# A change to a kernel

A Trainium2 kernel in raw Bass. Each change is traced through the code before it is run; then its result is given, and at the end why.

## The inputs

From the reference program:

~~~python
kernel_name = 'mk_recurrent_d1_jaxref_r2_ae2d22'
~~~

The reference program's inputs, by name, type and shape:

~~~text
L0_attn_x: float32 [4, 1024, 1024]
L0_attn_wq: float32 [1024, 1024]
L0_attn_wk: float32 [256, 1024]
L0_attn_wv: float32 [256, 1024]
L0_attn_wo: float32 [1024, 1024]
L0_ffn_in_gamma: float32 [1024]
L0_ffn_in_beta: float32 [1024]
L0_ffn_agg_w: float32 [1024, 1024]
L0_ffn_agg_b: float32 [1024]
L0_ffn_pn_gamma: float32 [1024]
L0_ffn_pn_beta: float32 [1024]
L0_ffn_d1_w: float32 [1024, 4096]
L0_ffn_d1_b: float32 [4096]
L0_ffn_d2_w: float32 [4096, 1024]
L0_ffn_d2_b: float32 [1024]
L0_ffn_bc_w: float32 [1024, 1024]
L0_ffn_bc_b: float32 [1024]
L0_ffn_gate_w: float32 [1024, 1024]
L0_ffn_gate_b: float32 [1024]
L0_ffn_out_gamma: float32 [1024]
L0_ffn_out_beta: float32 [1024]
~~~

## The kernel

This version passes the check below. Parts that the changes do not touch are left out, as marked.

~~~python
from contextlib import ExitStack
import numpy as np
import concourse.bass as bass
from concourse import mybir
F32 = mybir.dt.float32
F32R = mybir.dt.float32r
BF16 = mybir.dt.bfloat16
ALU = mybir.AluOpType
ACT = mybir.ActivationFunctionType
AX = mybir.AxisListType
P = 128
B, T, D = 4, 1024, 1024
H, KV, HD = 32, 8, 32
# ... lines 14 to 18 left out
HALF = T // 2
EO = HD // 2
PAIRS = H // 8
GROUPS = B * KV
# ... lines 23 to 97 left out
SQUARE = 32
SPREAD = HALF // SQUARE
A0 = 6
def build_kernel(nc, x, wqT, wkT, wvT, woT, in_g, in_b, agg_w, agg_b, pn_g, pn_b, d1_w, d1_b, d2_w, d2_b,
# ... lines 102 to 107 left out
    v_d = dram("v_scratch", (GROUPS, P, NT, HD), F32)
    y_d = dram("y_scratch", (1 + GROUPS, P, T), F32)
# ... lines 110 to 133 left out
def project_phase(nc, x, wqT, wkT, wvT, in_g, in_b, rope_c, rope_s, xt_d, q_d, k_d, v_d,
# ... lines 135 to 139 left out
    with ExitStack() as ctx:
        def sb(name, shape, dt):
            return ctx.enter_context(nc.sbuf_tensor(name, shape, dt))
        def ps(name, shape, dt):
            return ctx.enter_context(nc.psum_tensor(name, shape, dt))
        def sem(name):
            return ctx.enter_context(nc.semaphore(name))
# ... lines 147 to 316 left out
        def _(dve):
            for w, v in ((r_out, 1), (xt_out[0], 1), (xt_out[1], 1), (v_out, 1), (r2_done, 1),
                         (mul_done, 2), (vo_done, 2)):
                dve.sem_inc(w, v)
            def statistics(m):
# ... lines 322 to 327 left out
                dve.sem_inc(issue, 1)
# ... lines 329 to 333 left out
            def normalise(m):
                dve.wait_ge(rstd_done, m + 1)
                for t in range(4):
                    nc.vector.tensor_scalar(xin[:, t, :], xin[:, t, :], mv[:, t, 0:1], rstd[:, t:t + 1],
                                            ALU.subtract, ALU.mult).then_inc(xn_done, 1)
# ... lines 339 to 342 left out
            def last_tokens():
# ... lines 344 to 349 left out
                for k, eps in enumerate((EPS_X, EPS_F)):
# ... lines 351 to 356 left out
                    link(nc.vector.tensor_scalar(xl, xl, lmv[:, 0:1], lrs, ALU.subtract, ALU.mult))
                dve.wait_ge(gb_in, 32)
                link(nc.vector.tensor_tensor(xl, xl, gl, ALU.mult))
                nc.vector.tensor_tensor(xl, xl, bl, ALU.add).then_inc(xl_done, 1)
            statistics(0)
            normalise(0)
# ... lines 363 to 369 left out
            def turn(b, final):
                for half in range(2):
                    n = 2 * b + half
                    tok = slice(half * HALF, (half + 1) * HALF)
                    for q in range(NP):
                        if q == 1 and not (final and half):
                            normalise(n + 1)
# ... lines 377 to 381 left out
                        for o, e, s in ((0, 0, 0), (1, 0, 1), (2, 1, 1), (3, 1, 0)):
                            last = nc.vector.tensor_tensor(rt[:, o, :], bank[:, e, :], cs[:, s, tok], ALU.mult)
# ... lines 384 to 394 left out
                    for t in range(4):
                        for k in x_tiles(NP + t, final and half):
                            rest_x(n + 1, 1 - half, k)
            with dve.Fori(0, B - 1) as b:
                turn(b, False)
            turn(B - 1, True)
        @block.tensor
        def _(pe):
            def transpose_x(m, k, first=False):
                if k == 0:
                    pe.wait_ge(xn_done, 4 * m + 4)
                if not (first and k < 2):
                    pe.wait_ge(x2_done, KT * m + k - 1)
                for t in range(4):
                    last = nc.tensor.transpose(tr[k % 2][:, t * P:(t + 1) * P], xin[:, t, k * P:(k + 1) * P], ident[:])
                last.then_inc(tr_done, 1)
            def product(out, lhs, rhs):
                parts = [(0, 0), (0, 1), (1, 0)]
                for k in range(KT):
                    for a, c in parts:
                        last = nc.tensor.matmul(out, lhs[a](k), rhs[c](k), start=(k == 0 and (a, c) == (0, 0)),
                                                stop=(k == KT - 1 and (a, c) == (1, 0)))
                return last
            ws = (w1, w2)
            pe.wait_ge(const_ready, 8)
            for k in range(KT):
                transpose_x(0, k, first=True)
            pe.wait_ge(w2_done, KT)
            def turn(b, final):
                for half in range(2):
                    n = 2 * b + half
                    xs = [lambda k, p=p: xt[p][half][:, k, :] for p in range(2)]
                    pe.wait_ge(x2_done, KT * n + KT)
                    for q in range(NP):
                        bank = eo[(half + q) % 2]
                        pe.wait_ge(mul_done, NP * n + q + 1)
                        for e in range(2):
                            c0 = q * 256 + e * P
                            last = product(bank[:, e, :], [lambda k, w=w: w[:, k, c0:c0 + P] for w in ws], xs)
                            if e == 1:
                                last.then_inc(pair_done, 1)
                            for k in x_tiles(q, final and half)[e:e + 1]:
                                transpose_x(n + 1, k)
                        if q == 3 and final and half:
                            pe.wait_ge(xl_done, 1)
                            for k in range(KT):
                                last = nc.tensor.transpose(tr[0][:, k * B:(k + 1) * B], xl[:, k * P:(k + 1) * P], ident[0:B, 0:B])
                            last.then_inc(xlt_full, 1)
                    for t in range(4):
                        pe.wait_ge(vo_done, 4 * n + t + 1)
                        last = product(pv[t % 2][:, 0:KV * HD],
                                       [lambda k, p=p: xt[p][half][:, k, t * P:(t + 1) * P] for p in range(2)],
                                       [lambda k, w=w: w[:, k, QK + 256:WN] for w in ws])
                        last.then_inc(v_done, 1)
                        for k in x_tiles(NP + t, final and half):
                            transpose_x(n + 1, k)
            with pe.Fori(0, B - 1) as b:
                turn(b, False)
            turn(B - 1, True)
X_TR = [[], [], [0, 1], [2, 3], [4, 5], [6], [7], [], []]
def x_tiles(step, last_block):
    return [] if last_block else X_TR[step]
def attention_phase(nc, agg_w, agg_b, pn_g, pn_b, d1_w, d1_b, d2_w, d2_b, bc_b, pick,
                    q_d, k_d, v_d, y_d, ident, ident16, mask_q, mask_k, mhalf, bcast, xlt,
                    gate_w, xt_d, wch, xa, qs0, ks):
    QR = 3 * HD
    with ExitStack() as ctx:
        def sb(name, shape, dt):
            return ctx.enter_context(nc.sbuf_tensor(name, shape, dt))
        def ps(name, shape, dt):
            return ctx.enter_context(nc.psum_tensor(name, shape, dt))
        def sem(name):
            return ctx.enter_context(nc.semaphore(name))
        qs = [qs0, sb("qs1", [QR + 1, 2, REP, HALF], F32R)]
        vs = [sb(f"vs{i}", [P, NT, HD], F32) for i in range(2)]
        pr = [sb(f"pr{i}", [P, REP, PROB_W[i]], F32) for i in range(2)]
        acc = sb("acc", [P, REP, HALF], F32)
        acc0 = sb("acc0", [P, REP, HALF - P], F32)
        ones = sb("ones", [P, HD], F32)
        mx = [sb(f"mx{i}", [P, 2, REP, 4], F32) for i in range(2)]
# ... lines 475 to 481 stand in the diff
        hpre = sb("hpre", [P, KT, B], F32)
        b1c = sb("b1c", [P, KT], F32)
        t_in = sb("t_in", [P, KT, 32], F32)
        h_in = sb("h_in", [P, KT, 32], F32)
        th32 = sb("th", [P, KT, 32], F32)
        th = th32[:, :, 0:B]
        cen = sb("cen", [P, KT, B], F32)
        sq = sb("sq", [P, KT, B], F32)
        s1 = sb("s1", [P, B], F32)
        s2 = sb("s2", [P, B], F32)
        ve = sb("f_ve", [P, B], F32)
        rs = sb("f_rs", [P, B], F32)
        onesd = sb("onesd", [P, P], F32)
        fvec = sb("fvec", [P, 4, KT], F32)
        fbias = sb("fbias", [P, HALF], F32)
        picks = pr[0][:, 0, 0:2 * B * P]
        mxp = [ps(f"mxp{i}", [P, 2 * HALF], F32) for i in range(2)]
        stp = [ps(f"stp{i}", [P, HALF], F32) for i in range(2)]
        yp = ps("yp", [P, HALF], F32)
        trp = ps("trp", [P, 512], F32)
        k_in = [sem(f"a_k_in{i}") for i in range(2)]
        q0_in = [sem(f"a_q0_in{i}") for i in range(2)]
        q1_in = [sem(f"a_q1_in{i}") for i in range(2)]
        v_in = [sem(f"a_v_in{i}") for i in range(2)]
# ... lines 506 to 512 stand in the diff
        pick_done, bcast_done = sem("a_pick"), sem("a_bcast")
        st_done, act_done, add_done, add0_done = sem("a_st"), sem("a_act"), sem("a_add"), sem("a_add0")
        mx_done, mx_free = sem("a_mx"), sem("a_mx_free")
        pv_done, ys_done = sem("a_pv"), sem("a_ys")
        tr_full, tr_free = sem("a_tr_full"), sem("a_tr_free")
        hp_done, h_done, t_done = sem("a_hp"), sem("a_h"), sem("a_t")
        ln_sum, ln_rs = sem("a_ln_sum"), sem("a_ln_rs")
        sq_done = sem("a_sq")
        x0_in = sem("a_x0_in")
        link_s = sem("a_link")
        block = ctx.enter_context(nc.Block())
        TR0 = 7
        TR_STEP = NT * TRN + 2
        def trb(s, c, par):
            return TR0 + s * TR_STEP + (2 * c + par) * TRN
        uses = [{"fa": 0, ("mt", 1): 1, "fb": 2, "ft": 3, ("ss", 1): 4, ("ss", 0): 5, ("mt", 0): 6},
                {"fa": 0, ("mt", 1): 1, "fb": 2, "ft": 3, ("ss", 1): 4, "l0": 5, ("ss", 0): 6, "l1": 7, ("mt", 0): 8},
                {"fa": 0, ("mt", 1): 1, "fb": 2, "ft": 3, ("ss", 1): 4, ("ss", 0): 5, "ga": 6, "gb": 7}]
        def turns(engine, turn):
            for s in range(STEPS):
                with engine.Fori(0, CH - 1) as c:
                    for par in range(2):
                        turn(s, c, par, uses[0])
                for par in range(2):
                    if s < STEPS - 1:
                        turn(s, CH - 1, par, uses[par])
                    else:
                        turn(s, CH - 1, par, uses[2 * par], 2 - par)
        def products(e, n):
            return NPV * n + PV_ORDER.index(e) + 2
        LAST = trb(STEPS - 1, CH - 1, 1) + len(uses[2])
        @block.sync
        def _(sp):
            def load_v(par, m):
                sp.dma_start(vs[par][:], v_d[bass.ds(m, 1)].rearrange("a p t d -> (a p) t d")).then_inc(v_in[par], 16)
            def load_w(burst, src):
                for kh in range(2):
                    sp.dma_start(wch[burst][:, 2 * kh:2 * kh + 2, :], src(kh * 512 + burst * 256)
                                 .rearrange("(k p) n -> p k n", p=P)).then_inc(w_in[burst], 16)
            def whole(w):
                return lambda r: w[r:r + 256, :]
            def d1_chunk(c):
                return lambda r: d1_w[r:r + 256, bass.ds(c * D, D)]
            def d2_chunk(c):
                return lambda r: d2_w[bass.ds(c * D + r, 256), :]
            def load_q(half, par, blk):
                done = (q0_in, q1_in)[half][par]
                for p0, part in ((0, 0), (HD, 0), (2 * HD, 1)):
                    sp.dma_start(f32(qs[par][p0:p0 + HD, half, :, :]),
                                 q_d[bass.ds(blk, 1), part].rearrange("a e (f g) t -> (a e f) g t", g=2 * REP)
                                 [:, par * REP:(par + 1) * REP, half * HALF:(half + 1) * HALF]).then_inc(done, 16)
            def load_k(par, m):
                for p0, np_, part in ((0, 2 * HD, slice(0, 2)), (2 * HD, HD, slice(0, 1))):
                    sp.dma_start(f32(ks[par][p0:p0 + np_]), k_d[bass.ds(m // KV, 1), part]
                                 .rearrange("a r e (f g) t -> (a r e f) g t", g=KV)[:, bass.ds(m % KV, 1), :]
                                 .rearrange("p g t -> p (g t)")).then_inc(k_in[par], 16)
            def move_mt(half, par):
                sp.dma_start(f32(qs[par][QR:QR + 1, half, :, :]).rearrange("a h t -> a (h t)"),
                             f32(mt[half][:])).then_inc(m_in[2 * half + par], 16)
            def store_y(half, slot):
                sp.dma_start(y_d[bass.ds(slot, 1), :, half * HALF:(half + 1) * HALF]
                             .rearrange("a p t -> (a p) t"), ys[half][:]).then_inc(y_out[half], 16)
            load_w(0, whole(agg_w))
            load_w(1, whole(agg_w))
            for r, v in enumerate((agg_b, pn_g, pn_b, d2_b)):
                sp.dma_start(fvec[:, r, :], v).then_inc(c_in, 16)
            sp.dma_start(b1c[:], d1_b[0]).then_inc(b1_in, 16)
            load_v(0, 0)
            sp.wait_ge(init, 1)
            for nb in range(2):
                for r in range(B):
                    sp.dma_start(fbias[64 * nb + r:64 * nb + r + 1, :], bc_b[:, nb * HALF:(nb + 1) * HALF]).then_inc(c_in, 16)
            sp.wait_ge(tr_full, 3)
            load_w(0, whole(d1_w[:, 0:D]))
            sp.wait_ge(tr_full, 4)
            load_w(1, whole(d1_w[:, 0:D]))
            sp.wait_ge(tr_free, 3)
            move_mt(0, 0)
            load_q(0, 1, 0)
            def turn(s, c, par, use, left=3):
                it = s * CH + c
                n = it * 2 + par
                nxt = 1 - par
                tb = trb(s, c, par)
                if left > 1:
                    sp.wait_ge(st_done, NST * n + 1)
                    load_k(nxt, n + 1)
                    load_q(1, nxt, it + par)
                    sp.wait_ge(pv_done, products((1, 7), n))
                    load_v(nxt, n + 1)
                sp.wait_ge(tr_free, tb + use[("mt", 1)] + 2)
                move_mt(1, par)
                cn = (c + par) % CH
                cw = (cn + CH * ((it + 1) // (STEPS * CH))) % (CH + 1)
                sp.wait_ge(tr_full, tb + use["fa"] + 1)
                load_w(0, d2_chunk(c) if par == 0 else d1_chunk(cw))
                if left > 2:
                    sp.wait_ge(st_done, NST * n + HALF_ST + 1)
                    load_q(0, par, it + 1)
                sp.wait_ge(tr_full, tb + use["fb"] + 1)
                load_w(1, d2_chunk(c) if par == 0 else d1_chunk(cw))
                if par == 1 and left > 1:
                    sp.wait_ge(hp_done, it + 1)
                    sp.dma_start(b1c[:], d1_b[bass.ds(cn, 1)].rearrange("a p k -> (a p) k")).then_inc(b1_in, 16)
                if left == 1:
                    sp.wait_ge(tr_full, tb + use[("ss", 0)] + 1)
                    sp.dma_start(picks, pick).then_inc(c_in, 16)
                    sp.wait_ge(tr_full, tb + use["ga"] + 1)
                    load_w(0, whole(gate_w))
                sp.wait_ge(yn_done, 2 * n + 3)
                store_y(1, n)
                if left == 1:
                    sp.wait_ge(tr_full, tb + use["gb"] + 1)
                    load_w(1, whole(gate_w))
                if left > 1:
                    sp.wait_ge(tr_free, tb + use[("mt", 0)] + 2)
                    move_mt(0, nxt)
                sp.wait_ge(yn_done, 2 * n + 4)
                store_y(0, n + 1)
            turns(sp, turn)
            sp.wait_ge(yn_done, 2 * GROUPS + 3)
            store_y(1, GROUPS)
            for half in range(2):
                sp.wait_ge(y_out[half], 16 * (GROUPS + half) + 1)
            for par in range(2):
                sp.wait_ge(v_in[par], 16 * (GROUPS // 2))
                sp.wait_ge(w_in[par], 32 * (GROUPS + 3))
                sp.wait_ge(k_in[par], 32 * (GROUPS // 2))
                sp.wait_ge(q0_in[par], 48 * (GROUPS // 2))
                sp.wait_ge(q1_in[par], 48 * (GROUPS // 2))
            sp.wait_ge(b1_in, 16 * (GROUPS // 2))
        @block.gpsimd
        def _(pool):
            nc.gpsimd.memset(fbias[:], 0.0).then_inc(init, 1)
            for t in (t_in, h_in, th32):
                nc.gpsimd.memset(t[:], 0.0).then_inc(init, 1)
            nc.gpsimd.memset(onesd[:], 1.0 / D).then_inc(init, 1)
            for i in range(2):
                pool.wait_ge(init, 5 + i)
                nc.gpsimd.memset(f32(ks[i][QR:QR + 1, :]), -1.0).then_inc(init, 1)
            pool.wait_ge(init, 7)
            nc.gpsimd.memset(vs[1][:], 1.0).then_inc(init, 1)
            nc.gpsimd.memset(ones[:], 1.0).then_inc(init, 1)
            nc.gpsimd.memset(acc[:], 1.0).then_inc(init_p, 1)
            nc.gpsimd.memset(pr[1][:, :, PROB_W[1] - 768:], 1.0).then_inc(init_p, 1)
            def ln_pool(k, tu):
                pool.wait_ge(tr_free, tu + 2)
                nc.gpsimd.tensor_tensor(rs[:], ve[:], mhalf[:], ALU.pow).then_inc(ln_rs, 1)
                nc.gpsimd.tensor_tensor(th, th, fvec[:, 3, :].unsqueeze(2).to_broadcast([P, KT, B]), ALU.add)
                pool.wait_ge(ln_rs, 3 * k + 1)
                nc.gpsimd.tensor_tensor(cen[:], cen[:], rs[:].unsqueeze(1).to_broadcast([P, KT, B]),
                                        ALU.mult).then_inc(ln_rs, 1)
                pool.wait_ge(ln_rs, 3 * k + 2)
                nc.gpsimd.tensor_tensor(cen[:], cen[:], fvec[:, 1, :].unsqueeze(2).to_broadcast([P, KT, B]),
                                        ALU.mult).then_inc(ln_rs, 1)
# ... lines 668 to 677 stand in the diff
                    pool.wait_ge(act_done, NST * n + LAST_UNIT[(1, j)] + 1 - NST + A0)
                    pool.wait_ge(add_done, NADD * n + k + 1)
                    nc.gpsimd.tensor_tensor(acc[:, :, c0:HALF], acc[:, :, c0:HALF], pr[1][:, :, at:at + HALF - c0],
                                            ALU.add).then_inc(add_done, 1)
            def turn(s, c, par, use, left=3):
                n = (s * CH + c) * 2 + par
                tb = trb(s, c, par)
                late_additions(n)
                pool.wait_ge(tr_full, tb)
                for j in (1, 2, 3):
                    at, c0 = prob_piece(0, j)
                    if j > 1:
                        pool.wait_ge(add0_done, 3 * n + j - 1)
                    pool.wait_ge(act_done, NST * n + LAST_UNIT[(0, j)] + 1 + A0)
                    other = pr[0][:, :, P:HALF] if j == 1 else acc0[:, :, c0 - P:HALF - P]
                    nc.gpsimd.tensor_tensor(acc0[:, :, c0 - P:HALF - P], other, pr[0][:, :, at:at + HALF - c0],
                                            ALU.add).then_inc(add0_done, 1)
                for j in (1, 2, 3, 4):
                    at = prob_piece(1, j)[0]
                    if j == 1:
                        pool.wait_ge(tr_full, tb + use[("ss", 1)] + 1)
                    else:
                        pool.wait_ge(add_done, NADD * n + 3 + j)
# ... lines 701 to 710 stand in the diff
            pool.wait_ge(init_p, 3)
# ... lines 712 to 718 stand in the diff
            def copy_burst(tu):
                act.wait_ge(tr_full, tu + 1)
                nc.scalar.activation(fsb[:], trp[:], ACT.Copy).then_inc(tr_free, 1)
            def max_rows(half, tu):
                act.wait_ge(tr_full, tu + 1)
                nc.scalar.activation(mt[half][:], trp[0:REP * 4, 0:P], ACT.Copy).then_inc(tr_free, 1)
            def copy_y(half, k, pieces):
                act.wait_ge(pv_done, pieces)
                act.wait_ge(y_out[half], 16 * k + 1)
                nc.scalar.activation(ys[half][:], yp[:], ACT.Copy).then_inc(ys_done, 1)
            def squares(tu):
                act.wait_ge(tr_free, tu + 2)
                nc.scalar.activation(sq[:], cen[:], ACT.Square).then_inc(sq_done, 1)
            max_rows(0, 1)
            copy_burst(2)
            squares(5)
            def turn(s, c, par, use, left=3):
                it = s * CH + c
                n = it * 2 + par
                tb = trb(s, c, par)
                for u, (half, j, i) in enumerate(ST):
                    act.wait_ge(st_done, NST * n + u + 2)
                    if u == 0:
                        act.wait_ge(tr_full, tb)
                    if u == HALF_ST:
                        act.wait_ge(pv_done, NPV * n + 1)
                        act.wait_ge(add_done, NADD * n + 1)
                    if u == LAST_UNIT[(1, 4)] + 1:
                        act.wait_ge(tr_full, tb + use[("ss", 1)] + 1)
                    at, c0 = prob_piece(half, j)
                    at += i * P - half * HALF - c0
                    nc.scalar.activation(pr[half][:, :, at:at + P], stp[u % 2][:].rearrange("p (h t) -> p h t", h=REP),
                                         ACT.Exp, scale=SCALE).then_inc(act_done, 1)
                    for e in ACT_PLAN[u]:
                        if e[0] == "fc":
                            copy_burst(tb + use["fa"])
                        elif e[0] == "cy":
                            copy_y(e[1], n, products((1, 7) if e[1] else (0, 3), n))
                        elif e[0] == "gc":
                            if "ga" in use:
                                copy_burst(tb + use["ga"])
                        elif e[0] == "mt":
                            if e not in use:
                                continue
                            if e[1] == 0:
                                act.wait_ge(m_in[par], (it + 1) * 16)
                            elif par == 1:
                                act.wait_ge(m_in[2], (it + 1) * 16)
                            else:
                                act.wait_ge(st_done, n * NST + 1)
                            max_rows(e[1], tb + use[e])
                        elif e[0] == "lc" and "l0" in use:
                            squares(tb + use["l0"])
                        elif e[0] == "ge" and par == 0:
                            act.wait_ge(hp_done, it + 1)
                            nc.scalar.activation(h_in[:, :, 0:B], hpre[:], ACT.Gelu).then_inc(h_done, 1)
            turns(act, turn)
            copy_y(1, GROUPS, products((1, 7), GROUPS))
        @block.vector
        def _(dve):
            links = {"n": 0}
            def link(ins, base):
                links["n"] += 1
                ins.then_inc(link_s, 1)
                dve.wait_ge(link_s, base + links["n"])
            def bc(ap, n):
                return ap.unsqueeze(2).to_broadcast([ap.shape[0], ap.shape[1], n])
            def rows(ap):
                return ap.unsqueeze(1).to_broadcast([P, KT, B])
            def layernorm_sum():
                nc.vector.tensor_reduce(s1[:], th.rearrange("p k r -> p r k"), AX.X, ALU.add).then_inc(ln_sum, 1)
            def layernorm_centre(tu):
                dve.wait_ge(tr_full, tu + 1)
                nc.vector.tensor_tensor(cen[:], th, rows(trp[:, 0:B]), ALU.subtract).then_inc(tr_free, 1)
            def layernorm_squares(k):
                dve.wait_ge(sq_done, k + 1)
                nc.vector.tensor_reduce(s2[:], sq[:].rearrange("p k r -> p r k"), AX.X, ALU.add).then_inc(ln_sum, 1)
            def layernorm_var(tu):
                dve.wait_ge(tr_full, tu + 1)
# ... lines 798 to 810 stand in the diff
                dve.sem_inc(issue_v, 1)
                w, step = (i + 1) * P, 2 * HALF // per
                c0 = P if i == 4 else 0
                for hh in range(per):
                    last = nc.vector.tensor_tensor_reduce(
                        out=bcast[:, k % 2, hh * step:hh * step + w], in0=mxp[k % 2][:, hh * step + c0:hh * step + c0 + w], in1=mask_q[:, T - w:T],
                        scale=1.0, scalar=3 * NEG, op0=ALU.add, op1=ALU.max, accum_out=mx[par][:, i // 4, h + hh, i % 4:i % 4 + 1])
                last.then_inc(mx_free, 1)
            def add_burst(tu):
                dve.wait_ge(tr_full, tu + 1)
                nc.vector.tensor_tensor(fsb[:], trp[:], fsb[:], ALU.add).then_inc(tr_free, 1)
            def four(ap):
                return ap.rearrange("p (n c) r -> p n c r", n=2)
            def chunk_out(tu, into, base, addend):
                dve.wait_ge(tr_full, tu + 1)
                v = trp[:].rearrange("p (c n k r) -> p n c r k", c=4, n=2, k=2)
                link(nc.vector.tensor_tensor(four(fr[:]), v[:, :, :, 0:B, 0], four(addend), ALU.add), base)
                return nc.vector.tensor_tensor(four(into), v[:, :, :, 0:B, 1], four(fr[:]), ALU.add)
            for w, v in ((st_done, 1), (pv_done, 1), (add_done, 1), (ys_done, 1), (k_in[0], 32), (q0_in[0], 48), (q1_in[0], 48), (tr_free, 2), (tr_full, 1), (act_done, A0),
                         (y_out[0], 1), (y_out[1], 1), (yn_done, 2)):
                dve.sem_inc(w, v)
            dve.wait_ge(init, 5)
            nc.vector.tensor_copy(t_in[:, :, 0:B], xlt[:]).then_inc(t_done, 1)
            steps = {8: 1, 10: 2, 12: 3, 14: 4}
            for k in range(MX_LATE + 1):
                step = steps.get(k)
                if step == 1:
                    add_burst(3)
                elif step == 2:
                    dve.wait_ge(c_in, 16 * 12)
                    chunk_out(4, th, 0, bc(fvec[:, 0, :], B)).then_inc(tr_free, 1)
                    dve.wait_ge(tr_free, 6)
                    layernorm_sum()
                elif step == 3:
                    layernorm_centre(5)
                    layernorm_squares(0)
                elif step == 4:
                    layernorm_var(6)
                if k < MX_LATE:
                    row_max(k, k, 0)
            BASE = links["n"]
            def turn(s, c, par, use, left=3):
                it = s * CH + c
                base = it * LINKS_TURN + s * LINKS_STEP + BASE
                if par == 0:
                    links["n"] = 0
                n = it * 2 + par
                tb = trb(s, c, par)
                for slot in PLAN:
                    for e in slot:
                        if e[0] == "mx":
                            ahead = e[1] < MX_LATE
                            if ahead and left == 1:
                                continue
                            row_max(e[1], (n + ahead) * NMX + e[1], 1 - par if ahead else par)
                        elif e[0] == "rc":
                            reciprocals(e[1], n, tb + use[("ss", e[1])])
                        elif e[0] == "fs":
                            add_burst(tb + use["fb"])
                        elif e[0] == "ft":
                            tu = tb + use["ft"]
                            if par == 0:
                                dve.wait_ge(b1_in, (it + 1) * 16)
                                chunk_out(tu, hpre[:], base, bc(b1c[:], B)).then_inc(tr_free, 1)
                                dve.wait_ge(tr_free, tu + 2)
                                dve.sem_inc(hp_done, 1)
                            else:
                                chunk_out(tu, th, base, th).then_inc(tr_free, 1)
                                dve.wait_ge(tr_free, tu + 2)
                                if left == 1:
                                    dve.sem_inc(t_done, 1)
                        elif e[0] == "pk" and left == 1:
                            dve.wait_ge(pick_done, e[1] + 1)
                            nc.vector.tensor_copy(bcast[:, e[1], :], mxp[e[1] % 2][:]).then_inc(bcast_done, 1)
                        elif e[0] == "gs" and "gb" in use:
                            add_burst(tb + use["gb"])
                            dve.wait_ge(tr_free, tb + use["gb"] + 2)
                            nc.vector.tensor_tensor(fsb[:], fsb[:], fbias[:], ALU.add).then_inc(t_done, 1)
                        elif e[0] == "ls" and "l0" in use:
                            layernorm_sum()
# ... lines 891 to 899 left out
            reciprocals(1, GROUPS, LAST)
        @block.tensor
        def _(pe):
# ... lines 903 to 919 left out
            def scores(u, count, par):
# ... lines 921 to 925 left out
                if i == j:
                    last = nc.tensor.matmul(bank, ident16[:], mask_k[:].unsqueeze(1).to_broadcast([P, REP, P]),
# ... lines 928 to 935 left out
            def prob_sums(half, tu):
                fill(tu)
                pieces = [(acc, 0, HALF)] if half == 1 else [(pr[0], 0, P), (acc0, P, HALF)]
                for src, c0, c1 in pieces:
                    for h in range(REP):
                        last = nc.tensor.matmul(trp[h * HD:(h + 1) * HD, c0:c1], ones[:], src[:, h, 0:c1 - c0],
                                                start=True, stop=True)
                last.then_inc(tr_full, 1)
            def last_sums(tu):
                fill(tu)
                for j in (4, 5, 6, 7):
                    at, c0 = prob_piece(1, j)
                    for h in range(REP):
                        src = acc[:, h, :] if j == 4 else pr[1][:, h, at:at + HALF - c0]
                        last = nc.tensor.matmul(trp[h * HD:(h + 1) * HD, c0:HALF], ones[:], src,
                                                start=(j == 4), stop=(j == 7))
                last.then_inc(tr_full, 1)
            def fill(tu):
                pe.wait_ge(tr_free, tu + 1)
            def max_transpose(half, tu, par):
                fill(tu)
                nc.tensor.transpose(trp[0:REP * 4, 0:P], mx[par][:, half, :, :].rearrange("p h i -> p (h i)"),
                                    ident[:]).then_inc(tr_full, 1)
            def burst(which, tu, src, calls, parts=(0, 1)):
                if parts[0] == 0:
                    fill(tu)
                    pe.wait_ge(w_in[which], calls)
                for kk in parts:
                    for nb in range(2):
                        for kh in range(2):
                            r = 32 * (2 * nb + kh)
                            last = nc.tensor.matmul(trp[r:r + 32, :], src[:, kh * 4 + which * 2 + kk, :],
# ... lines 968 to 971 left out
            def burst_transpose(tu):
                fill(tu)
                for cc in range(4):
                    last = nc.tensor.transpose(trp[:, cc * P:(cc + 1) * P], fsb[:, cc * P:(cc + 1) * P], ident[:])
                last.then_inc(tr_full, 1)
            def mean(tu, v, count):
                fill(tu)
                pe.wait_ge(ln_sum, count)
                nc.tensor.matmul(trp[:, 0:B], onesd[:], v[:], start=True, stop=True).then_inc(tr_full, 1)
# ... lines 981 to 1004 left out
            def turn(s, c, par, use, left=3):
# ... lines 1006 to 1008 left out
                for u in range(NST):
# ... lines 1010 to 1014 left out
                    for e in PLAN[u]:
                        if e[0] == "pv":
# ... lines 1017 to 1022 left out
                            if j == 0:
                                pe.wait_ge(ys_done, 2 * n + half + 2)
# ... lines 1025 to 1043 left out
                        elif e[0] == "ga" and "ga" in use:
                            pe.wait_ge(t_done, STEPS + 2)
                            burst(0, tb + use["ga"], th32, (GROUPS + 2) * 32)
                        elif e[0] == "gb" and "gb" in use:
                            burst(1, tb + use["gb"], th32, (GROUPS + 2) * 32)
                        elif e[0] == "pk" and left == 1:
                            b = e[1]
                            if b == 0:
                                pe.wait_ge(mx_free, GROUPS * NMX)
# ... lines 1053 to 1081 left out
            pe.wait_ge(act_done, GROUPS * NST + A0)
            values(1, 6, 1)
            values(1, 7, 1)
            pe.wait_ge(add_done, NADD * GROUPS + 1)
# ... lines 1086 to 1088 left out
def output_phase(nc, x, woT, gate_b, out_g, out_b, xt_d, y_d, mhalf, bcast, wch, xa, ya, o2_last, out):
    TILES = B * NT
    with ExitStack() as ctx:
        def sb(name, shape, dt):
            return ctx.enter_context(nc.sbuf_tensor(name, shape, dt))
        def ps(name, shape, dt):
            return ctx.enter_context(nc.psum_tensor(name, shape, dt))
        def sem(name):
            return ctx.enter_context(nc.semaphore(name))
# ... lines 1098 to 1147 left out
        def _(pool):
            def load_xa(nn):
                pool.sem_inc(issue, 1)
# ... lines 1151 to 1153 left out
            def load_ya(nn):
                pool.sem_inc(issue, 1)
# ... lines 1156 to 1190 left out
        def _(dve):
            for w, v in ((out_done[0], 1), (out_done[1], 1), (o_free, 2)):
                dve.sem_inc(w, v)
# ... lines 1194 to 1202 left out
            with dve.Fori(0, TILES // 2) as m:
                for par in range(2):
# ... lines 1205 to 1211 left out
                    def stats(src, eps, which):
# ... lines 1213 to 1215 left out
                        dve.sem_inc(issue_v, 1)
# ... lines 1217 to 1225 left out
                    link(nc.vector.tensor_scalar(A, X, mv[:, 0:1], rstd[:, 0:1], ALU.subtract, ALU.mult))
                    link(nc.vector.tensor_tensor(C, C, bcast[:, bass.ds(n // NT, 1), :]
                                                 .rearrange("p a d -> p (a d)"), ALU.mult))
                    link(nc.vector.tensor_tensor(A, A, C, ALU.add))
                    stats(A, EPS_F, 1)
                    link(nc.vector.tensor_scalar(A, A, mv[:, 0:1], rstd[:, 1:2], ALU.subtract, ALU.mult))
                    link(nc.vector.tensor_tensor(A, A, vecs[1], ALU.mult))
# ... lines 1233 to 1236 left out
                    link(nc.vector.tensor_tensor(A, A, C, ALU.mult))
                    nc.vector.tensor_tensor(A, op[par][:], A, ALU.mult).then_inc(o_free, 1)
# ... lines 1239 to 1315 left out
~~~

## The check

Each version is built for the chip and then run in the instruction-level simulator with its race detector on. The run must end, and the outputs must be finite and agree with the reference within bounds. A version can fail by a data race, a semaphore race, a deadlock, NaN or inf, wrong values, a read of memory that it has not written, or a refusal by the build. The simulator fills memory that was never written with NaN and refuses most reads of bytes that still belong to an earlier tile. The race detector takes semaphore waits and drains, with what follows from them, as order. Queue order serves between TensorE's matmuls and transposes, except in the row-tile case below; on another engine it does not order a compute instruction's write after an earlier compute instruction's read, whatever the distance. It also counts as data races, when nothing orders them, two engines on one PSUM bank and 32-partition quadrant, reads included; two matmuls from different row tiles of one tiling mode into one bank and quadrant; and two Pool instructions in which different Q7 cores both read or both write the same 16 partitions, the cores being counted from each operand's start partition. A wait on an engine's compute instruction covers its earlier compute instructions. Most reads of SBUF or PSUM bytes last written under another tensor's name are refused, padding included.

## Change 1, to the kernel above

~~~diff
--- before.py
+++ after.py
@@ -475,7 +475,6 @@
         mt = [sb(f"mt{i}", [REP * 4, P], F32R) for i in range(2)]
         sq_t = sb("sq_t", [P, SPREAD, SQUARE], F32)
         rr = [sb(f"rr{i}", [P, SPREAD], F32) for i in range(2)]
-        rinv = [sb(f"rinv{i}", [P, HALF], F32) for i in range(2)]
         ys = [sb(f"ys{i}", [P, HALF], F32) for i in range(2)]
         fsb = sb("fsb", [P, HALF], F32)
         fr = sb("fr", [P, KT, B], F32)
@@ -506,7 +505,7 @@
         m_in = [sem(f"a_m_in{i}") for i in range(4)]
         w_in = [sem(f"a_w_in{i}") for i in range(2)]
         y_out = [sem(f"a_y_out{i}") for i in range(2)]
-        rr_done, rc_done, yn_done = sem("a_rr"), sem("a_rc"), sem("a_yn")
+        tq_done, rr_done, rc_done, yn_done = sem("a_tq"), sem("a_rr"), sem("a_rc"), sem("a_yn")
         b1_in, c_in = sem("a_b1_in"), sem("a_c_in")
         issue_v = sem("a_issue_v")
         init, init_p = sem("a_init"), sem("a_init_p")
@@ -668,10 +667,6 @@
                 pool.wait_ge(ln_rs, 3 * k + 3)
                 nc.gpsimd.tensor_tensor(t_in[:, :, 0:B], cen[:], fvec[:, 2, :].unsqueeze(2).to_broadcast([P, KT, B]),
                                         ALU.add).then_inc(t_done, 1)
-            def normalise(half, n):
-                pool.wait_ge(ys_done, 2 * n + 3 - half)
-                pool.wait_ge(rc_done, 2 * n + 2 - half)
-                nc.gpsimd.tensor_tensor(ys[half][:], ys[half][:], rinv[half][:], ALU.mult).then_inc(yn_done, 1)
             def late_additions(n):
                 for k, j in enumerate((5, 6, 7)):
                     at, c0 = prob_piece(1, j)
@@ -701,10 +696,7 @@
                     pool.wait_ge(act_done, NST * n + LAST_UNIT[(1, j)] + 1 + A0)
                     other = pr[1][:, :, 0:HALF] if j == 1 else acc[:]
                     nc.gpsimd.tensor_tensor(acc[:], other, pr[1][:, :, at:at + HALF], ALU.add).then_inc(add_done, 1)
-                    if j == 1:
-                        normalise(1, n)
                     if j == 2:
-                        normalise(0, n)
                         if "l1" in use:
                             ln_pool(s + 1, tb + use["l1"])
             ln_pool(0, 6)
@@ -712,7 +704,6 @@
             for part in range(2):
                 nc.gpsimd.dma_start(xa[part], xt_d[0, part, :, :, 0:P]).then_inc(x0_in, 16)
             turns(pool, turn)
-            normalise(1, GROUPS)
             pool.wait_ge(x0_in, 32)
         @block.scalar
         def _(act):
@@ -798,13 +789,17 @@
                 nc.vector.tensor_scalar(ve[:], trp[:, 0:B], EPS_F, None, ALU.add).then_inc(tr_free, 1)
             def reciprocals(half, k, tu):
                 dve.wait_ge(tr_full, tu + 1)
-                nc.vector.transpose(sq_t[:].rearrange("p a u -> p (a u)"), trp[:]).then_inc(tr_free, 1)
-                dve.wait_ge(tr_free, tu + 2)
+                nc.vector.transpose(sq_t[:].rearrange("p a u -> p (a u)"), trp[:]).then_inc(tq_done, 1)
+                dve.wait_ge(tq_done, 2 * k + 2 - half)
                 nc.vector.reciprocal(rr[half][:], sq_t[:, :, 0]).then_inc(rr_done, 1)
-                dve.wait_ge(yn_done, 2 * k + 2 - half)
                 dve.wait_ge(rr_done, 2 * k + 2 - half)
-                nc.vector.transpose(rinv[half][:], rr[half][:].unsqueeze(2).to_broadcast([P, SPREAD, SQUARE])
+                nc.vector.transpose(trp[:], rr[half][:].unsqueeze(2).to_broadcast([P, SPREAD, SQUARE])
                                     ).then_inc(rc_done, 1)
+                dve.wait_ge(ys_done, 2 * k + 3 - half)
+                dve.wait_ge(rc_done, 2 * k + 2 - half)
+                nc.vector.tensor_tensor(ys[half][:], ys[half][:], trp[:], ALU.mult).then_inc(yn_done, 1)
+                dve.wait_ge(yn_done, 2 * k + 4 - half)
+                dve.sem_inc(tr_free, 1)
             def row_max(k, count, par):
                 i, h, per = MX[k]
                 dve.wait_ge(mx_done, count + 1)
~~~

### Trace

1. The hunks, in order.
 - Hunk 1 drops `rinv`, two [P, 512] F32 tiles in SBUF (4 KiB per partition freed).
 - Hunk 2 adds the semaphore `tq_done`.
 - Hunk 3 removes Pool's `normalise`, with its waits on `ys_done` and `rc_done` and its increment of `yn_done`.
 - Hunk 4 removes its two calls per turn.
 - Hunk 5 removes the tail call for GROUPS.
 - Hunk 6 rewrites `reciprocals`: the first transpose increments `tq_done`; the second writes `trp` in PSUM; a Vector multiply updates `ys[half]` and increments `yn_done`; `dve.sem_inc(tr_free, 1)` releases the bank last.

2. Space and names. SBUF shrinks. `rinv` has no printed user left. One more semaphore joins the phase; the full count cannot be formed from the printed lines, but the growth is one.

3. Operand legality. `trp` is F32 [P, 512], one 2 KiB bank. The Vector engine may write PSUM in a 4-byte dtype (PSUM page of the Trainium skill), so the second transpose has a legal output. Its source `rr[half]`, broadcast to [P, 16, 32], and its 512-element output keep the old shapes. The multiply reads `ys[half]` from SBUF and `trp` from PSUM: one PSUM tensor input, which is the allowed number. In0 and out are the same tile with the same pattern. Pool no longer works on any of this, so no Pool operand is in PSUM.

4. Values. `sq_t[:, :, 0]` takes one column of each 32x32 block, `rr` inverts it, and the broadcast transpose lays it out across each block. The result that stood in `rinv` now stands in `trp`, all 128 partitions and 512 columns. The product with `ys` is element for element as before.

5. Counts of the first three semaphores. `tq_done` starts at 0. For n=0, half 1 the increment gives 1 and the wait asks 2*0+2-1=1; for half 0 it gives 2 and asks 2. For n=15: 31 and 32. The tail with k=32, half 1: 65 and 65. `rr_done` and `rc_done` follow the same series, both from 0. This presumes half 1 before half 0 each turn; `uses` has ("ss", 1): 4 before ("ss", 0): 5 or 6, which fixes it.

6. Counts of `ys_done` and `yn_done`. `ys_done` is seeded with 1. In turn n `copy_y(1, n)` brings it to 2n+2, and `copy_y(0, n)` to 2n+3. The new wait `2 * k + 3 - half` asks 2n+2 and 2n+3: exact. At the tail `copy_y(1, GROUPS)` brings 66, and 2*32+3-1=66. `yn_done` is seeded with 2; the multiply makes 3 (n=0, half 1) and 4 (half 0), and `2 * k + 4 - half` asks 3 and 4. The tail gives 67, asked both by Vector and by SP's `2 * GROUPS + 3`. SP's per-turn waits 2n+3 and 2n+4 still match.

7. Does anything overwrite `trp` while Vector works in it? Entry is `dve.wait_ge(tr_full, tu + 1)`, after PE's sums. Inside, the read of `trp` ends at the `tq_done` wait, before the transpose that writes it; that write ends at `rc_done`, before the multiply; the multiply ends at `yn_done`. Only then does `dve.sem_inc(tr_free, 1)` run. PE's next write goes through `fill`, which asks `tr_free >= tu' + 1` with tu'=tu+1, that is tu+2, reached only by this increment. ACT's readers of the bank wait for a later `tr_full`. The bank has one user at a time, so no collision appears.

8. Is the bare `sem_inc` too early? A sequencer increment is no completion signal, as the Trainium skill's PSUM page warns. Here the sequencer first waits on `yn_done`, which is attached to the multiply itself, so the increment is ordered after completion. There is still one increment per use, so `tr_free` after use tu is tu+2 as before; the waits on mt1, mt0, l0 and l1 keep their numbers.

9. `has_written` bits. Vector writes leave them alone. The next sums, `mean` and transposes start fresh (`start=True`, `start=(j == 4)` with column 0 covered). The flag line in `burst` is left out.

10. `ys[half]` hazards. ACT writes it after `y_out[half]` reaches 16*k+1, so after the preceding store; Vector reads and writes after `ys_done`; SP stores after `yn_done`. Write after read is closed by `y_out`. `sq_t` is rewritten only after `rr_done`, `rr[half]` only after `rc_done`, both waited by Vector.

11. What did Pool's removed waits also order? After `normalise(1, n)` Pool goes on to add into `acc`. The overwrite of `acc` at j=1 follows `pool.wait_ge(tr_full, tb + use[("ss", 1)] + 1)`, so PE's reading is done without `normalise`. Reads of `pr[1]` have their `act_done` waits, and j>1 has `add_done`. `acc0` is protected by `pool.wait_ge(tr_full, tb)`. `ln_pool` begins with its own `tr_free` wait on l1. Nothing printed depended on the removed waits.

12. Does Vector now block on ACT in a cycle? The new edge: `tr_free` of ("ss", h) needs `copy_y(h, n)`. For half 1, the copy needs `products((1, 7), n)` and an old store. PE itself asks `ys_done, 2 * n + half + 2` before the first value product of half 0 (2n+2), so this copy must be made early in the turn, while ("ss", 1) is the fifth use, after fa, mt1, fb and ft. It also needs SP's `store_y(1, n-1)`, which lies in the preceding SP turn.

13. For half 0 the copy needs `products((0, 3), n)` and `store_y(0, n)`, which SP issues at the end of turn n-1 after `yn_done` 2n+2; that was already given by Vector in turn n-1. PE asks 2n+3 before the first value product of half 1, so `copy_y(0, n)` is also forced before that product. A cycle could arise if ACT waited for mt0 or ga (uses behind ss0) before this copy, or if Vector reached rc 0 before a `row_max` that PE needs first. `PLAN` and `ACT_PLAN` are left out, so this edge cannot be followed to an end; no printed line shows a cycle.

14. Last turn (left == 1): SP waits for `tr_full` of ga before `store_y(1, n)`. ga's fill needs rc 0 finished, which needs `copy_y(0, 31)` and `y_out[0]` from turn 30. It does not need `store_y(1, 31)`. `copy_y(1, GROUPS)` needs that store, but comes after the turns. The tail's values precede it on PE, and LAST's release has no printed waiter. No cycle here.

15. Weighing. Legality, values, counts and bank ownership all close. The riskiest new access is the Vector write into `trp` followed by its read; it closes with `dve.wait_ge(rc_done, 2 * k + 2 - half)` before the multiply, and the handover of the bank closes with `dve.wait_ge(yn_done, 2 * k + 4 - half)` before `dve.sem_inc(tr_free, 1)`. The remaining risk is a deadlock through the plan order in step 13, possible but unsupported by the printed lines. The forecast is a pass.

Verdict before the run: it passes the check (chance of passing: 82 in 100).

### Result

The version passed the check.

## Why change 1 passed

A near version failed with a data race:

~~~text
RaceCondition: Single-core race (core 0)
READ(sq_t) without proper synchronization with prior op WRITE(sq_t) which is DVE instruction #581, but this READ is only synchronized with DVE instructions through #576.
Prior Instruction I-7728 : DVE StreamTranspose wait:S[a_tr_full]>=R[DVE_tmp_7713] out=[dt.float32@sq_t_set:[[512, 128], [1, 512]]] in=[dt.float32@trp_set:[[512, 128], [1, 512]]]  update:S[a_sq]++1
Current Instruction I-7734 : DVE Reciprocal wait:S[a_sq]>=R[DVE_tmp_7731] out=[dt.float32@rr1_set:[[16, 128], [1, 16]]] in=[dt.float32@sq_t_set:[[512, 128], [32, 16]]]  update:S[a_rr]++1
~~~

From that version to this one:

~~~diff
--- before.py
+++ after.py
@@ -506,5 +506,5 @@
         w_in = [sem(f"a_w_in{i}") for i in range(2)]
         y_out = [sem(f"a_y_out{i}") for i in range(2)]
-        sq_done, rr_done, rc_done, yn_done = sem("a_sq_done"), sem("a_rr"), sem("a_rc"), sem("a_yn")
+        tq_done, rr_done, rc_done, yn_done = sem("a_tq"), sem("a_rr"), sem("a_rc"), sem("a_yn")
         b1_in, c_in = sem("a_b1_in"), sem("a_c_in")
         issue_v = sem("a_issue_v")
@@ -790,6 +790,6 @@
             def reciprocals(half, k, tu):
                 dve.wait_ge(tr_full, tu + 1)
-                nc.vector.transpose(sq_t[:].rearrange("p a u -> p (a u)"), trp[:]).then_inc(sq_done, 1)
-                dve.wait_ge(sq_done, 2 * k + 2 - half)
+                nc.vector.transpose(sq_t[:].rearrange("p a u -> p (a u)"), trp[:]).then_inc(tq_done, 1)
+                dve.wait_ge(tq_done, 2 * k + 2 - half)
                 nc.vector.reciprocal(rr[half][:], sq_t[:, :, 0]).then_inc(rr_done, 1)
                 dve.wait_ge(rr_done, 2 * k + 2 - half)
~~~

The easiest place to break is the Vector read of `sq_t` straight after the Vector write. The code first waits with `dve.wait_ge(tq_done, 2 * k + 2 - half)`. That exact count holds only if every increment that it does not count is ordered after the wait or after the increments that it counts, and `tq_done` is printed in one `then_inc` only. It asks 1 and 2 in turn 0, and 65 at the tail.

In the near version the name was `sq_done`. A later line, `sq_done = sem("a_sq")`, rebinds it. Both users then shared one semaphore, and the message shows `S[a_sq]` as update of the StreamTranspose and as wait of the Reciprocal. ACT's `squares` increments it too, with `.then_inc(sq_done, 1)`. `squares(5)` runs before the turns, and its one increment already meets the first wait of 1. The Reciprocal into `rr1` was therefore synchronized only through #576 and not with write #581. That the extra count comes from `squares` is read from the code; the pair is named by the message.

The rule comes from the check: the detector takes waits as order. The Vector engine page agrees that its DRAIN does not make a same-engine read-after-write safe. The `trp` handover is kept by `dve.wait_ge(yn_done, 2 * k + 4 - half)` before `dve.sem_inc(tr_free, 1)`.

The trace in hindsight. Step 5 came nearest, with exact `tq_done` counts, and steps 7 and 8 closed the handover of `trp`. Step 5 gave the series from 0 but did not check whether the name was bound again or had a second incrementer, which is what the near run turned on. Step 13 rested on the left-out `PLAN` and `ACT_PLAN`; the pass settles its deadlock doubt for the simulator. Steps 2 and 9 also left a total and a flag line unseen, and the simulated run met no fault there. The chip itself was not run.

To carry over. When a change adds a semaphore in a function with many local names, check that the Python name is not bound again before the closures use it, and that every increment of that semaphore is counted in its wait, or is ordered after that wait or after the increments that the wait counts.
